# A change to a kernel

A Trainium2 kernel in Tile for eight cores. Each change is traced through the code before it is run; then its result is given, and at the end why.

## The inputs

From the reference program:

~~~python
kernel_name = 'mk_xattn_ffn_d2_seqx_r4_aa91db'
~~~

The reference program's inputs, by name, type and shape, before any split over the cores:

~~~text
x: bfloat16 [4, 512, 256]
ctx_1024: bfloat16 [4, 1024, 256]
L0_xattn_cos: bfloat16 [1024, 32]
L0_xattn_sin: bfloat16 [1024, 32]
L0_xattn_ln_lat_g: bfloat16 [256]
L0_xattn_ln_lat_b: bfloat16 [256]
L0_xattn_ln_ctx_g: bfloat16 [256]
L0_xattn_ln_ctx_b: bfloat16 [256]
L0_xattn_Wq: bfloat16 [256, 1024]
L0_xattn_Wkv: bfloat16 [256, 2048]
L0_xattn_Wo: bfloat16 [1024, 256]
L0_xattn_bo: bfloat16 [256]
L0_ffn_router_w: bfloat16 [8, 256]
L0_ffn_router_b: bfloat16 [8]
L0_ffn_expert_w: bfloat16 [8, 256, 256]
L0_ffn_expert_b: bfloat16 [8, 256]
L1_xattn_Wq: bfloat16 [256, 16, 64]
L1_xattn_bq: bfloat16 [16, 64]
L1_xattn_Wk: bfloat16 [256, 16, 64]
L1_xattn_bk: bfloat16 [16, 64]
L1_xattn_Wv: bfloat16 [256, 16, 64]
L1_xattn_bv: bfloat16 [16, 64]
L1_xattn_Wo: bfloat16 [16, 64, 256]
L1_xattn_bo: bfloat16 [256]
L1_ffn_Wq: bfloat16 [256, 512]
L1_ffn_Wk: bfloat16 [256, 512]
L1_ffn_Ws: bfloat16 [256, 40]
L1_ffn_Wd: bfloat16 [256, 40]
L1_ffn_Wv: bfloat16 [5, 256, 64]
L1_ffn_Wo: bfloat16 [5, 64, 256]
~~~

## The kernel

This version passes the check below. Parts that the changes do not touch are left out, as marked.

~~~python
import concourse.bass as bass
import concourse.tile as tile
from concourse import mybir
from concourse import replica_groups as RG
from concourse.masks import make_identity
BF = mybir.dt.bfloat16
F32 = mybir.dt.float32
U32 = mybir.dt.uint32
AF = mybir.ActivationFunctionType
ALU = mybir.AluOpType
AX = mybir.AxisListType
POOL = mybir.EngineType.Pool
EPS = 1e-5
CLIP_LO = 1.670170079024566e-05
CLIP_HI = 59874.14171519782
SAFE_LO, SAFE_HI = 1e-30, 1e25
def input_shard_spec():
    return {
        "x": (("core_a", "core_b"), "hbm", None),
        "ctx_1024": (("core_a", "core_b"), "hbm", None),
        "L0_xattn_cos": ("hbm", None),
        "L0_xattn_sin": ("hbm", None),
    }
def _route(arm, to_rank):
    node = getattr(arm, "node_id_4", 0)
    base = arm.logical - arm.logical % 8
    s = RG.logical_to_physical_core_id(arm.logical, node)
    d = RG.logical_to_physical_core_id(base + to_rank, node)
    a = RG.CoreAddress.from_physical(d)
    return dict(pid=a.pnc, routing_id=a.rid, dma_engine_mask=RG.get_dma_mask_from_physical(s, d))
def _engines(rank_from, rank_to):
    s = RG.logical_to_physical_core_id(rank_from, 0)
    d = RG.logical_to_physical_core_id(rank_to, 0)
    return bin(RG.get_dma_mask_from_physical(s, d)).count("1")
def kernel(tc, ins, outs):
    nc = tc.nc
    ins = {k: v[:] for k, v in ins.items()}
    PE, ACT, DVE, PL, SP = nc.tensor, nc.scalar, nc.vector, nc.gpsimd, nc.sync
# ... lines 39 to 41 left out
    with contextlib.ExitStack() as es:
        W = es.enter_context(tc.sbuf_pool(name="w", bufs=1))
        R = es.enter_context(tc.sbuf_pool(name="r", bufs=3))
        ps = es.enter_context(tc.psum_pool(name="ps", bufs=2))
        es.enter_context(tc.manual_schedule())
        def wt(name, shape, dt=BF, tag=None):
            return W.tile(shape, dt, name=name, tag=tag or name, bufs=1)
        def pm(name, tag):
            return ps.tile([128, 512], F32, name=name, tag=tag, bufs=1)
        def pmb(name, tag):
            return ps.tile([128, 1024], BF, name=name, tag=tag, bufs=1)
        vec = wt("vec", [32, 128])
        vrow, flat, r0 = {}, {}, 0
        for nm in ("L0_xattn_ln_ctx_g", "L0_xattn_ln_ctx_b", "L0_xattn_ln_lat_g", "L0_xattn_ln_lat_b", "L1_xattn_bq", "L1_xattn_bk", "L1_xattn_bv"):
# ... lines 56 to 59 left out
        vecl = wt("vecl", [24, 128])
        def vload(eng, nm):
            n = flat[nm].shape[0]
            if vrow[nm] < 8:
                eng.dma_start(out=vec[vrow[nm]:vrow[nm] + n, :], in_=flat[nm])
            else:
                eng.dma_start(out=vecl[vrow[nm] - 8:vrow[nm] - 8 + n, :], in_=flat[nm])
# ... lines 67 to 76 left out
        for nm in ("L0_xattn_ln_ctx_g", "L0_xattn_ln_ctx_b", "L0_xattn_ln_lat_g", "L0_xattn_ln_lat_b"):
# ... lines 78 to 85 left out
        def load_w(name, src, cols):
            t = wt(name, [128, 2, cols])
            SP.dma_start(out=t[:], in_=src.rearrange("(k p) f -> p k f", p=128))
            return t
# ... lines 90 to 97 left out
        for nm in ("L1_xattn_bk", "L1_xattn_bq", "L1_xattn_bv"):
# ... lines 99 to 109 left out
        wsd = wt("wsd", [128, 2, 80])
# ... lines 111 to 121 left out
        def late_weights():
            late["wq1"] = a = wt("wq1", [128, 2, 1024], tag="wq")
            SP.dma_start(out=a[:], in_=ins["L1_xattn_Wq"].rearrange("(k p) h f -> p k (h f)", p=128))
            late["wo1"] = b = wt("wo1", [128, 8, 256], tag="wks")
            SP.dma_start(out=b[:], in_=ins["L1_xattn_Wo"].rearrange("(n a) k f -> (a k) n f", a=2))
        gat = wt("gat", [128, 8, 2, 256])
        ident = wt("ident", [128, 128])
# ... lines 129 to 144 left out
        tri = wt("tri", [128, 5, 5])
        PL.memset(tri[:], 1.0)
        PL.affine_select(out=tri[:], in_=tri[:], compare_op=ALU.is_gt, fill=0.0, base=0, pattern=[[1, 5], [-1, 5]], channel_multiplier=0)
        def keep_warm(n, tag, bufs=1):
            if bufs == 1:
                wu = pm("wu", tag)[:]
            else:
                wu = ps.tile([128, 2, 512], F32, name="wu", tag=tag, bufs=bufs)[:, 0, :]
            for _ in range(n):
                PE.matmul(wu, wz[:, 0:128], wz[:], start=True, stop=True)
# ... lines 155 to 175 left out
        def send(dst, src):
            s = cc.sems[sem_no[0]]
            sem_no[0] += 1
            for arm in tc.SwitchCoreId([POOL], n=128):
                cc.remote_dma(dst[:], src[:], remote_sem=s, **_route(arm, (arm.logical % 8) ^ 1))
            pending.append((dst, s))
        def recv(dst):
            while any(d is dst for d, _ in pending):
                d, s = pending.popleft()
                cc.wait_inc(s, _engines(0, 1), acquire=[d[:]])
        def rsqrt(var, n, name, scale=1.0, eps=0):
            y = R.tile([128, n], F32, name=name + "y", tag=f"ny{n}")
            ACT.activation(out=y[:], in_=var, func=AF.Ln, scale=scale, bias=epsc[:, eps:eps + 1])
            ACT.activation(out=y[:], in_=y[:], func=AF.Exp, scale=-0.5)
            return y
        def stats(mv, src, n):
            for i in range(n):
                st = R.tile([128, 6], F32, name="st", tag="st", bufs=4)
                DVE.bn_stats(out=st[:], in_=src(i))
                DVE.bn_aggr(out=mv[:, i, :], in_=st[:])
        def ln_gen(src, name, res, lag=True):
            mv = R.tile([128, 1, 2], F32, name=name + "mv", tag="mv1")
            stats(mv, lambda i: src, 1)
            yield NEXT
            r = rsqrt(mv[:, :, 1], 1, name)
            if lag:
                yield NEXT
            xn = R.tile([128, 256], BF, name=name + "xn", tag="xn")
            DVE.tensor_scalar(out=xn[:], in0=src, scalar1=mv[:, 0, 0:1], scalar2=r[:, 0:1], op0=ALU.subtract, op1=ALU.mult)
            res.append(xn)
            yield 0
        def transpose2(xn, tag):
            p = pmb("pT", tag)
            for k in range(2):
                PE.transpose(p[:, k * 128:(k + 1) * 128], xn[:, k * 128:(k + 1) * 128], ident[:])
            return p
        def evac2(p):
            t = R.tile([128, 2, 128], BF, name="xnT", tag="xnT")
            DVE.tensor_copy(t[:], p[:, 0:256].rearrange("p (k t) -> p k t", k=2))
            return t
# ... lines 216 to 229 left out
        def vcol(nm, k):
            return vc[:, vrow[nm] + k:vrow[nm] + k + 1]
        wks = wt("wks", [128, 2, 1024], tag="wks")
        def swap_halves(hf, e0, e1):
            cols = slice(hf * 512, (hf + 1) * 512)
            for q, eng in ((0, e0), (1, e1)):
                for k in range(2):
                    o = wks[:, k, cols].rearrange("p (h t f) -> p h t f", t=2, f=32)[:, :, q, :]
                    i_ = wkv0[:, k, cols].rearrange("p (h t f) -> p h t f", t=2, f=32)[:, :, 1 - q, :]
                    eng(o, i_)
        lnx = []
        for i in range(2):
            lnx.append(R.tile([128, 256], BF, name="ln", tag="xn"))
# ... lines 243 to 245 left out
        pr = ps.tile([128, 2, 1024], BF, name="pr", tag="sc", bufs=2)
# ... lines 247 to 263 left out
        pl_ = ps.tile([128, 2, 1024], BF, name="pl", tag="sc", bufs=2)
# ... lines 265 to 272 left out
        def flush():
            while evq:
                evq.popleft()[1]()
        def nb():
            banks.append(banks.pop(0))
            t = banks[-1]
            while any(b == t for b, _ in evq):
                evq.popleft()[1]()
            return t
        def k0_task(pr_):
            t = []
            for i, w_ in enumerate((wkv0, wks)):
# ... lines 285 to 288 left out
                def ev(i=i, p_=p_):
                    t.append(R.tile([128, 512], BF, name=f"t{i}", bufs=2))
                    DVE.tensor_tensor(out=t[i][:], in0=p_[:], in1=ropeT[:, i, :], op=ALU.mult)
                    if i == 1:
                        (DVE if pr_ < 2 else PL).tensor_tensor(out=k0o[pr_ // 2][:, pr_ % 2, :], in0=t[0][:], in1=t[1][:], op=ALU.add)
                        if pr_ % 2 == 1:
                            send(k0r[pr_ // 2], k0o[pr_ // 2])
# ... lines 296 to 301 left out
        def q0_task(g):
            tag = nb()
            p = pm("pq0", tag)
            for j in range(2):
                pr_ = 2 * g + j
                for k in range(2):
                    PE.matmul(p[:, j * 256:(j + 1) * 256], wq0[:, k, pr_ * 128:(pr_ + 1) * 128], latT[:, k, :], start=(k == 0), stop=(k == 1))
            evq.append((tag, lambda: ACT.copy(q0[g][:], p[:].rearrange("p (j t) -> p j t", j=2))))
            yield 0.53
        def copier():
            return ACT.copy if side[0] == "A" else DVE.tensor_copy
        def v_task(dst, rem, lhs, w, off, hh, engs):
            for i in range(4):
                tag = nb()
                p = pm("pv_", tag)
                for k in range(2):
                    PE.matmul(p[:], lhs(k)[:, i * 128:(i + 1) * 128], w[:, k, off + hh * 512:off + (hh + 1) * 512], start=(k == 0), stop=(k == 1))
                def ev(i=i, p=p):
                    (engs or copier())(dst[hh][:, i, :, 0:64], p[:].rearrange("p (h f) -> p h f", f=64))
                    if i == 3:
                        send(rem[hh], dst[hh])
                evq.append((tag, ev))
                yield 0.53
        NEXT = "next slot"
        held = {}
        lanes = {"chain": deque(), "bulk": deque()}
        tasks = {}
        class Task:
            def __init__(self, name, gen, lane):
                self.gen, self.lane, self.done, self.name, self.flushed = gen, lane, False, name, False
                tasks[name] = self
                lanes[lane].append(self)
        def step(lane):
            q = lanes[lane]
            while q:
                try:
                    c = next(q[0].gen)
                    held[lane] = c == NEXT
                    return c
                except StopIteration:
                    q[0].done = True
                    q.popleft()
            return None
        def is_done(nm):
            if nm[0] == "k":
                return nm[1] in qready if isinstance(nm, tuple) else tasks[nm].done
            if isinstance(nm, tuple):
                return tasks[f"chain1_{nm[1]}"].done
            return tasks[nm].done
        def ensure(names):
            for nm in names:
                if isinstance(nm, tuple):
                    for _ in range(200):
                        if is_done(nm):
                            break
                        step("chain")
                    assert is_done(nm), nm
            names = [nm for nm in names if not isinstance(nm, tuple)]
            names = [nm for nm in names if not tasks[nm].flushed]
            for nm in names:
                t = tasks[nm]
                n = 0
                while not t.done:
                    step(t.lane)
                    n += 1
                    assert n < 200, nm
            if any(tasks[nm].lane == "bulk" for nm in names):
                flush()
                for t in tasks.values():
                    t.flushed = t.done
        class Slot:
            def __init__(self, scores, cols, clip, pv, post, needs, needs_pv, rv=()):
                self.scores, self.cols, self.clip, self.pv, self.post = scores, cols, clip, pv, post
                self.needs, self.needs_pv, self.rv = needs, needs_pv, rv
                self.s = self.P = self.post2 = None
        def emit_scores(sl):
            ensure(sl.needs)
            sl.s = ps.tile([128, 2, 512], F32, name="s", tag="sc", bufs=2)
            sl.scores(sl.s)
        def emit_exp(sl):
            sl.P = R.tile([128, 2, 512], BF, name="P", tag="P", bufs=4)
            n = sl.cols
            ACT.activation(out=sl.P[:, :, 0:n], in_=sl.s[:, :, 0:n], func=AF.Exp, scale=0.125)
        def emit_clip(sl):
            if sl.clip:
                DVE.tensor_scalar(out=sl.P[:], in0=sl.P[:], scalar1=CLIP_LO, scalar2=CLIP_HI, op0=ALU.max, op1=ALU.min)
        def chain_step():
            if held.get("chain"):
                held["chain"] = False
            else:
                step("chain")
        def pipeline(slots, events, rate, stop):
            N = stop
            def at(n, f):
                if 0 <= n < N:
                    f(slots[n])
            def pv(sl):
                ensure(sl.needs_pv)
                sl.pv(sl.P)
            def post(sl):
                if sl.post:
                    sl.post()
            emit_scores(slots[0])
            emit_scores(slots[1])
            for m in range(0, N, 2):
                for n in (m, m + 1):
# ... lines 408 to 411 left out
                flush()
                for t in tasks.values():
                    t.flushed = t.done
                at(m - 2, pv)
                chain_step()
# ... lines 417 to 423 left out
                for _ in range(k - k // 2):
                    step("bulk")
                chain_step()
                at(m, emit_clip)
                at(m + 1, emit_clip)
                emit_scores(slots[m + 2])
                emit_scores(slots[m + 3])
                for _ in range(k // 2):
                    step("bulk")
                chain_step()
        on = [[wt(f"on{L}_{t}", [128, 16, 64]) for t in range(2)] for L in range(2)]
        normed = set()
        rcs = [[wt(f"rcs{L}_{t}", [128, 16 if L < 2 else 8], F32) for t in range(2)] for L in range(3)]
        def check_sums(rc, n):
            ok = R.tile([128, 16], F32, name="ok", bufs=1)[:, 0:n]
            DVE.tensor_scalar(out=ok, in0=rc, scalar1=SAFE_LO, scalar2=None, op0=ALU.is_ge)
            DVE.scalar_tensor_tensor(out=ok, in0=rc, scalar=SAFE_HI, in1=ok, op0=ALU.is_le, op1=ALU.mult)
            okr = R.tile([128, 1], BF, name="okr", bufs=2)
            DVE.tensor_reduce(out=okr[:], in_=ok, axis=AX.X, op=ALU.min)
            return okr
        def count_ok(okr, tag):
            p = pm("pok", tag)
            PE.matmul(p[0:1, 0:1], okr[:], onec[:], start=True, stop=True)
            return p
        def flag_bad(p):
            flag = R.tile([1, 1], I32, name="flag", bufs=2)
            DVE.tensor_scalar(out=flag[:], in0=p[0:1, 0:1], scalar1=127.5, scalar2=None, op0=ALU.is_lt)
            return flag
        def load_flag(flag):
            return nc.values_load(flag[:], min_val=0, max_val=1)
        def safe_head(q, ks, vs, dst, tags, tagT):
            nb_ = len(ks)
            sc_ = [pm(f"ss{i}", tags[i]) for i in range(nb_)]
            mx = R.tile([128, 2], F32, name="smx", bufs=1)
            for i in range(nb_):
                w = 512 // len(ks[i])
                for c, k in enumerate(ks[i]):
                    PE.matmul(sc_[i][:, c * w:(c + 1) * w], q, k, start=True, stop=True)
                DVE.tensor_reduce(out=mx[:, i:i + 1], in_=sc_[i][:], axis=AX.X, op=ALU.max)
            if nb_ == 2:
                DVE.tensor_reduce(out=mx[:, 0:1], in_=mx[:], axis=AX.X, op=ALU.max)
            DVE.tensor_scalar(out=mx[:, 0:1], in0=mx[:, 0:1], scalar1=-0.125, scalar2=None, op0=ALU.mult)
            P = wt("sP", [128, 2, 512], tag="v0o0")
            for i in range(nb_):
                ACT.activation(out=P[:, i, :], in_=sc_[i][:], func=AF.Exp, scale=0.125, bias=mx[:, 0:1])
            pT = pmb("spT", tagT)
            for b in range(4 * nb_):
                PE.transpose(pT[:, b * 128:(b + 1) * 128], P[:, b // 4, (b % 4) * 128:(b % 4 + 1) * 128], ident[:])
            PT = wt("sPT", [128, 1024], tag="v0o1")
            DVE.tensor_copy(PT[:, 0:512 * nb_], pT[:, 0:512 * nb_])
            o = pm("so", tags[0])
            for b in range(4 * nb_):
                PE.matmul(o[:, 0:65], PT[:, b * 128:(b + 1) * 128], vs[b], start=(b == 0), stop=(b == 4 * nb_ - 1))
            DVE.reciprocal(out=mx[:, 1:2], in_=o[:, 64:65])
            DVE.tensor_scalar(out=dst, in0=o[:, 0:64], scalar1=mx[:, 1:2], scalar2=None, op0=ALU.mult)
        def padded_q():
            qz = wt("qz", [128, 2, 128], tag="cn")
            DVE.memset(qz[:], 0.0)
            return qz
        def pad_q(qz, q, j):
            for h in range(2):
                rows = slice(64 * h, 64 * h + 64)
                DVE.tensor_copy(qz[rows, h, :], q[rows, bass.ds(j, 1), :].rearrange("p a t -> p (a t)"))
        def safe1(t, xo):
# ... lines 488 to 497 left out
            oT = R.tile([128, 8, 128], BF, name="oT", tag="oT", bufs=1)
# ... lines 499 to 504 left out
        def attn_slots(L, order, q, ko, kr, vo, vr, kneed, vneed):
# ... lines 506 to 510 left out
            for pair, t, g in order:
                def scores(s, pair=pair, t=t, g=g):
                    kt = (kr if g else ko)[pair // 2]
                    if g:
                        recv(kt)
                    for i in range(4):
                        for h in range(2):
                            rows = slice(64 * h, 64 * h + 64)
                            PE.matmul(s[:, h, i * 128:(i + 1) * 128], kt[rows, pair % 2, i * 128:(i + 1) * 128], q(pair, t)[rows], start=True, stop=True)
                def pv(P, pair=pair, t=t, g=g):
                    key = (pair // 2, t)
                    first = key not in banks
                    if first:
                        banks[key] = ps.tile([128, 4, 65], F32, name="o", tag="o", bufs=1)
                    o = banks[key]
                    vt = (vr if g else vo)[pair // 4]
                    if g:
                        recv(vt)
                    left[key] -= 1
                    for i in range(4):
                        for h in range(2):
                            PE.matmul(o[:, 2 * (pair % 2) + h, :], P[:, h, i * 128:(i + 1) * 128], vt[:, i, (pair % 4) * 2 + h, :], start=first and i == 0 and h == 0, stop=(g == 1 and i == 3), skip_group_check=True)
                def post(pair=pair, t=t):
                    key = (pair // 2, t)
                    if left[key] or (L, t, pair // 2) in normed:
                        return
                    normed.add((L, t, pair // 2))
                    o = banks[key]
                    rc = rcs[L][t][:, 4 * (pair // 2):4 * (pair // 2) + 4]
                    DVE.reciprocal(out=rc, in_=o[:, :, 64])
                    DVE.tensor_tensor(out=on[L][t][:, 4 * (pair // 2):4 * (pair // 2) + 4, :], in0=o[:, :, 0:64], in1=rc.unsqueeze(2).to_broadcast([128, 4, 64]), op=ALU.mult)
# ... lines 542 to 562 left out
        def oproj(L, t, wo, bias, resid, tagT, tagO, res):
            oT = R.tile([128, 8, 128], BF, name="oT", tag="oT", bufs=1)
            po = None
            for g in range(4):
                while (L, t, g) not in normed:
                    yield 0.0
                if L == 1 and g == 3:
                    okr = check_sums(rcs[1][t][:], 16)
                p = pmb("oTp", tagT)
                for j in range(2):
                    pr_ = 2 * g + j
                    PE.transpose(p[:, j * 128:(j + 1) * 128], on[L][t][:, 2 * pr_:2 * pr_ + 2, :].rearrange("p h f -> p (h f)"), ident[:])
                if L == 1 and g == 3:
                    cnt = count_ok(okr, "m2")
                yield 0.14
                DVE.tensor_copy(oT[:, 2 * g:2 * g + 2, :], p[:, 0:256].rearrange("p (k t) -> p k t", k=2))
                if tagO != tagT or g == 3:
                    if L == 1 and g == 3:
                        flag = flag_bad(cnt)
                    if po is None:
                        po = pm("po", tagO)
                        PE.matmul(po[:, 0:256], ones[:], bias()[:], start=True, stop=False)
                    for k in (range(2 * g, 2 * g + 2) if tagO != tagT else range(8)):
                        PE.matmul(po[:, 0:256], oT[:, k, :], wo()[:, k, :], start=False, stop=(k == 7))
                    yield 0.3 if tagO != tagT else NEXT
            xo = R.tile([128, 256], F32, name="xo", tag="xres", bufs=4)
            DVE.tensor_tensor(out=xo[:], in0=po[:, 0:256], in1=resid(), op=ALU.add)
            res.append(xo)
            if L == 1:
                bad = load_flag(flag)
                with tc.If(bad != 0, preferred_fallthrough_block=False):
                    safe1(t, xo)
        x1, x2, x3 = [[], []], [[], []], [[], []]
        def moe(t):
# ... lines 597 to 609 left out
            lg = R.tile([128, 8], F32, name="lg")
            DVE.tensor_copy(lg[:], pl[:, 0:8])
            mx = R.tile([128, 8], F32, name="mx")
            DVE.max(out=mx[:], in_=lg[:])
            nm_ = R.tile([128, 1], F32, name="nm")
            DVE.tensor_scalar(out=nm_[:], in0=mx[:, 0:1], scalar1=-1.0, scalar2=None, op0=ALU.mult)
            ix = R.tile([128, 8], U32, name="ix")
            DVE.max_index(out=ix[:], in_max=mx[:], in_values=lg[:])
            ixf = R.tile([128, 1], F32, name="ixf")
            DVE.tensor_copy(ixf[:], ix[:, 0:1])
            yield NEXT
            ex = R.tile([128, 8], F32, name="ex")
            sm = R.tile([128, 1], F32, name="sm")
# ... lines 623 to 625 left out
            cwb = R.tile([128, 8], BF, name="cwb")
# ... lines 627 to 630 left out
            cwT = R.tile([8, 128], BF, name="cwT")
# ... lines 632 to 652 left out
            x2_ = R.tile([128, 256], F32, name=nm + "x2", tag="xres", bufs=4)
# ... lines 654 to 674 left out
            def ev():
                if side[0] == "A":
                    ACT.activation(out=k1o[pr_ // 2][:, pr_ % 2, :], in_=p[:], func=AF.Identity, bias=vcol("L1_xattn_bk", pr_))
                else:
                    DVE.tensor_scalar(out=k1o[pr_ // 2][:, pr_ % 2, :], in0=p[:], scalar1=vcol("L1_xattn_bk", pr_), scalar2=None, op0=ALU.add)
                if pr_ % 2 == 1:
                    send(k1r[pr_ // 2], k1o[pr_ // 2])
# ... lines 682 to 705 left out
        def chain0(t):
            yield from oproj(0, t, lambda: wo0, lambda: bo0, lambda: xin[:, t, :], "m0", "m1", x1[t])
            yield from moe(t)
            yield from q1_gen(t)
        bo1v = wt("bo1v", [1, 256])
        def bias1_task():
            bvb = wt("bvb", [128, 8])
            DVE.tensor_copy(bvb[:], vc[:, vrow["L1_xattn_bv"]:vrow["L1_xattn_bv"] + 8])
            tag = nb()
            p = pm("pbo", tag)
            for k in range(8):
                PE.matmul(p[0:1, 0:256], bvb[:, k:k + 1], late["wo1"][:, k, :], start=(k == 0), stop=(k == 7))
            evq.append((tag, lambda: DVE.tensor_tensor(out=bo1v[:], in0=p[0:1, 0:256], in1=bo1[:], op=ALU.add)))
            yield 1.05
        qf = {}
        qready = set()
        dgs = {}
        def dgt(t):
            big = wt(f"dg{t}", [128, 6, 5, 128], tag="AB"[t])
            sm_ = [wt(f"dg{t}_{i}", [128, 5, 128], tag=f"k0o{2 * t + i}") for i in range(2)]
            dgs[t] = lambda h: big[:, h] if h < 6 else sm_[h - 6][:]
            return dgs[t]
        mo = [wt(f"mo{t}", [128, 8, 5], F32) for t in range(2)]
        def top2(l, out, name, eng):
            n = l.shape[1]
            G, E = (R.tile([128, 16, 5, 5], BF, name=name + c, tag="G", bufs=2)[:, 0:n] for c in "GE")
            other = l.unsqueeze(2).to_broadcast([128, n, 5, 5])
            me = l.unsqueeze(3).to_broadcast([128, n, 5, 5])
            DVE.tensor_tensor(out=G, in0=other, in1=me, op=ALU.is_gt)
            DVE.tensor_tensor(out=E, in0=other, in1=me, op=ALU.is_equal)
            eng.tensor_tensor(out=E, in0=E, in1=tri[:].unsqueeze(1).to_broadcast([128, n, 5, 5]), op=ALU.mult)
            eng.tensor_tensor(out=G, in0=G, in1=E, op=ALU.add)
            rk = R.tile([128, n, 5], F32, name=name + "rk", tag=f"rk{n}", bufs=1)
            if eng is DVE:
                DVE.reduce_sum(out=rk[:], in_=G, axis=AX.X)
            else:
                eng.tensor_tensor(out=rk[:], in0=G[:, :, :, 0], in1=G[:, :, :, 1], op=ALU.add)
                for i in range(2, 5):
                    eng.tensor_tensor(out=rk[:], in0=rk[:], in1=G[:, :, :, i], op=ALU.add)
                for _ in range(4):
                    yield 0
            DVE.tensor_scalar(out=out, in0=rk[:], scalar1=1.5, scalar2=None, op0=ALU.is_lt)
        def ffn_gen(t, tb):
            nm = f"f{t}"
            xr = []
            yield from ln_gen(x3[t][0][:], nm, xr, t == 0)
            p = transpose2(xr[0], "m0")
            if t == 0:
                yield 0
            xT = evac2(p)
            if t == 0:
                yield 0
            pk = pm(nm + "pk", "m1")
            for j in range(4):
                for k in range(2):
                    PE.matmul(pk[:, j * 128:(j + 1) * 128], wkf[:, k, j * 128:(j + 1) * 128], xT[:, k, :], start=(k == 0), stop=(k == 1))
            pg = pm(nm + "pg", "m0")
            for k in range(2):
                PE.matmul(pg[:, 0:80], xT[:, k, :], wsd[:, k, :], start=(k == 0), stop=(k == 1))
            pq = pm(nm + "pq", "m2")
            for j in range(4):
                for k in range(2):
                    PE.matmul(pq[:, j * 128:(j + 1) * 128], wqf[:, k, j * 128:(j + 1) * 128], xT[:, k, :], start=(k == 0), stop=(k == 1))
            px = pg[:, 128:448]
            for k in range(2):
                PE.matmul(px, xT[:, k, :], wvf[:, k].rearrange("p e f -> p (e f)"), start=(k == 0), stop=(k == 1))
            if t == 0:
                yield NEXT
            ACT.copy(kfo[t][:], pk[:].rearrange("p (j t) -> p j t", j=4))
            send(kfr[t], kfo[t])
            gl = R.tile([128, 2, 8, 5], F32, name="gl")
            DVE.tensor_copy(gl[:], pg[:, 0:80].rearrange("p (a h e) -> p a h e", a=2, e=5))
            qf[t] = wt(f"qf{t}", [128, 4, 128], tag=f"q0_{t}")
            DVE.tensor_copy(qf[t][:], pq[:].rearrange("p (j t) -> p j t", j=4))
            qready.add(t)
            sg = R.tile([128, 8, 5], F32, name="sg")
            ACT.activation(out=sg[:], in_=gl[:, 0], func=AF.Exp, scale=-1.0)
            xv = R.tile([128, 5, 64], BF, name="xv", bufs=2)
            ACT.copy(xv[:], px.rearrange("p (e f) -> p e f", e=5))
            yield 0
            mv_ = R.tile([128, 8, 5], F32, name="mv_")
            ge = PL if t == 0 else DVE
            if t == 0:
                both = R.tile([128, 16, 5], F32, name="both", bufs=1)
                yield from top2(gl[:].rearrange("p a h e -> p (a h) e"), both[:], nm + "vo", ge)
                DVE.tensor_copy(mv_[:], both[:, 0:8])
                DVE.tensor_copy(mo[t][:], both[:, 8:16])
            else:
                yield from top2(gl[:, 0], mv_[:], nm + "v", ge)
            DVE.tensor_scalar(out=sg[:], in0=sg[:], scalar1=1.0, scalar2=None, op0=ALU.add)
            DVE.reciprocal(out=sg[:], in_=sg[:])
            wv = R.tile([128, 8, 5], BF, name="wv")
            ge.tensor_tensor(out=wv[:], in0=sg[:], in1=mv_[:], op=ALU.mult)
            yield 0
            tmp = R.tile([128, 5, 8, 64], BF, name="tmpv", bufs=1)
            for e in (4, 3, 0, 1, 2):
                (PL if e >= 3 else DVE).tensor_tensor(out=tmp[:, e], in0=xv[:, e, :].unsqueeze(1).to_broadcast([128, 8, 64]), in1=wv[:, :, e].unsqueeze(2).to_broadcast([128, 8, 64]), op=ALU.mult)
                if t == 0 and e < 3:
                    yield 0
            if t == 1:
                yield from top2(gl[:, 1], mo[t][:], nm + "o", ge)
            else:
                yield 0
            dg = dgt(t)
            def diag(eng, h):
                if eng is PL:
                    PL.tensor_tensor(out=dg(h), in0=ident[:].unsqueeze(1).to_broadcast([128, 5, 128]), in1=mo[t][:, h, :].unsqueeze(2).to_broadcast([128, 5, 128]), op=ALU.mult)
                else:
                    for e in range(5):
                        eng.tensor_scalar(out=dg(h)[:, e, :], in0=ident[:], scalar1=mo[t][:, h, e:e + 1], scalar2=None, op0=ALU.mult)
            if t == 1:
                diag(PL, 2)
            yield 0
            pvv = pm(nm + "pvv", "m0")
            for e in range(5):
                PE.matmul(pvv[:], ident[:], tmp[:, e].rearrange("p h f -> p (h f)"), start=(e == 0), stop=(e == 4))
            if t == 0:
                yield NEXT
            DVE.tensor_copy(vfo[t][:, :, 0:64], pvv[:].rearrange("p (h f) -> p h f", f=64))
            send(vfr[t], vfo[t])
            if t == 0:
                for h in range(8):
                    diag(PL, h)
            else:
                diag(PL, 3)
                for h in (0, 1, 6):
                    diag(DVE, h)
                yield 0
                for h in (4, 5):
                    diag(PL, h)
        def late_diag():
            for h in (7,):
                for e in range(5):
                    ACT.mul(dgs[1](h)[:, e, :], ident[:], mo[1][:, h, e:e + 1])
        def chain1(t, tagO, tb):
            yield from oproj(1, t, lambda: late["wo1"], lambda: bo1v, lambda: x2[t][0][:], "m0", "m1", x3[t])
            yield from ffn_gen(t, tb)
        fbank = {}
        def ffn_slot(units):
            def scores(s):
                for u, (pair, t, kh) in enumerate(units):
                    recv(kfr[kh])
                    for i, kt in enumerate((kfo[kh], kfr[kh])):
                        for h in range(2):
                            rows = slice(64 * h, 64 * h + 64)
                            c = (2 * u + i) * 128
                            PE.matmul(s[:, h, c:c + 128], kt[rows, pair, :], qf[t][rows, pair, :], start=True, stop=True)
            def bank(pair, t):
                key = t if pair < 3 else 2
                return key, (2 * pair if pair < 3 else 2 * t)
            def pv(P):
                for u, (pair, t, kh) in enumerate(units):
                    key, c = bank(pair, t)
                    first = key not in fbank
                    if first:
                        fbank[key] = ps.tile([128, 6, 65], F32, name=f"fo{key}", tag=("o", "m2", "m1")[key], bufs=1)
                    o = fbank[key]
                    recv(vfr[kh])
                    for i, vt in enumerate((vfo[kh], vfr[kh])):
                        for h in range(2):
                            b = (2 * u + i) * 128
                            PE.matmul(o[:, c + h, :], P[:, h, b:b + 128], vt[:, 2 * pair + h, :], start=first and i == 0 and h == 0, stop=(kh == 1 and i == 1), skip_group_check=True)
            need = [("k", kh) for _, _, kh in units] + [("k", t) for _, t, _ in units]
            return Slot(scores, 256 * len(units), False, pv, None, need, [("v", kh) for _, _, kh in units])
        def ffn_norm(t):
            for key, c, h0, n in ((t, 0, 0, 6), (2, 2 * t, 6, 2)):
                o = fbank[key]
                rc = rcs[2][t][:, h0:h0 + n]
                DVE.reciprocal(out=rc, in_=o[:, c:c + n, 64])
                DVE.tensor_tensor(out=nf[t][:, h0:h0 + n, :], in0=o[:, c:c + n, 0:64], in1=rc.unsqueeze(2).to_broadcast([128, n, 64]), op=ALU.mult)
        nf = [wt(f"nf{t}", [128, 8, 64]) for t in range(2)]
        zrow = wt("zrow", [1, 384])
        PL.memset(zrow[:], 0.0)
        yout = wt("yout", [128, 2, 256])
        def mixed(t, tag):
            p = pm(f"pcT{t}", tag)
            PE.matmul(p[:, 0:384], zrow[:, 0:128], zrow[:, 0:384], start=True, stop=False, skip_group_check=True)
            return p
        def mix(p, t, heads):
            for h in heads:
                w, d = nf[t][:, h, :], dgs[t](h)
                last = h == heads[-1]
                PE.matmul(p[0:64, 0:256], w, d[:, 0:2, :].rearrange("p e t -> p (e t)"), start=False, stop=last, skip_group_check=True)
                PE.matmul(p[64:128, 0:256], w, d[:, 2:4, :].rearrange("p e t -> p (e t)"), start=False, stop=last, skip_group_check=True)
                PE.matmul(p[0:64, 256:384], w, d[:, 4, :], start=False, stop=last, skip_group_check=True)
        def safe_ffn(t):
            qz = padded_q()
            with tc.For_i(0, 4, 1) as j:
                pad_q(qz, qf[t], j)
                for h in range(2):
                    ks = [[kt[kh][:, bass.ds(j, 1), :].rearrange("p a s -> p (a s)") for kh in range(2) for kt in (kfo, kfr)]]
                    vs = [vt[kh][:, bass.ds(2 * j + h, 1), :].rearrange("p a f -> p (a f)") for kh in range(2) for vt in (vfo, vfr)]
                    safe_head(qz[:, h, :], ks, vs, nf[t][:, bass.ds(2 * j + h, 1), :].rearrange("p a f -> p (a f)"), ("o",), "m0")
            p = mixed(t, "m0")
            mix(p, t, range(8))
            project(t, p, "o")
        def project(t, p, tag):
            cT = R.tile([128, 3, 128], BF, name="cT")
            ACT.copy(cT[:, 0:2, :], p[:, 0:256].rearrange("p (b t) -> p b t", b=2))
            DVE.tensor_copy(cT[0:64, 2, :], p[0:64, 256:384])
            po = pm("pfo", tag)
            for b in range(3):
                n = 128 if b < 2 else 64
                PE.matmul(po[:, 0:256], cT[0:n, b, :], wof[0:n, b, :], start=(b == 0), stop=(b == 2))
            DVE.tensor_tensor(out=yout[:, t, :], in0=po[:, 0:256], in1=x3[t][0][:], op=ALU.add)
        def ffn_out(t):
            s = cc.sems[16 + t]
            for arm in tc.SwitchCoreId([POOL], n=128):
                cc.remote_dma(gat[:, arm.logical % 8, t, :], yout[:, t, :], remote_sem=s, **_route(arm, 0))
        def out_store(t):
            total = sum(_engines(r, 0) for r in range(8))
            for arm in tc.SwitchCoreId([POOL], n=128):
                if arm.logical % 8 == 0:
                    cc.wait_inc(cc.sems[16 + t], total, acquire=[gat[:, :, t, :]])
            SP.dma_start(out=outs[0].rearrange("b (h p n) f -> p (b h) n f", h=2, n=2)[:, :, t, :], in_=gat[:, :, t, :])
# ... lines 921 to 923 left out
        for _ in q0_task(0):
# ... lines 925 to 927 left out
        def v0_task(hh, engs):
            return v_task(v0o, v0r, lambda k: ctxnTk[k], wkv0, 1024, hh, engs)
        def v1_task(hh, engs):
            return v_task(v1o, v1r, lambda k: ctxT["t"][:, k, :], wv1, 0, hh, engs)
        def late_task():
            late_weights()
            yield 0
        def set_banks(l):
            banks[:] = l
        set_banks(["m0", "m1", "m2"])
        for nm, g in [("v0_0", v0_task(0, None)), ("k0_2", k0_task(2)), ("k0_3", k0_task(3)), ("q0_1", q0_task(1)),
                      ("k0_4", k0_task(4)), ("q0_2", q0_task(2)), ("k0_5", k0_task(5)), ("v0_1", v0_task(1, ACT.copy)),
                      ("k0_6", k0_task(6)), ("k0_7", k0_task(7)), ("q0_3", q0_task(3)), ("late", late_task()),
                      ("moew", moe_w_task()), ("ctxT", ctxT_task())]:
# ... lines 942 to 951 left out
        slots = attn_slots(0, order0, lambda p, t: q0[p // 2][:, p % 2, t * 128:(t + 1) * 128], k0o, k0r, v0o, v0r,
                           lambda p, t: [f"k0_{p | 1}", f"q0_{p // 2}"], lambda p: [f"v0_{p // 4}"])
# ... lines 954 to 958 left out
        def at_L0B():
            set_banks(["m2"])
            Task("chain0_0", chain0(0), "chain")
            for nm, g in [("k1_0", k1_task(0)), ("k1_1", k1_task(1)), ("v1_0", v1_task(0, None)), ("k1_2", k1_task(2)), ("k1_3", k1_task(3)),
                          ("k1_4", k1_task(4)), ("k1_5", k1_task(5)), ("v1_1", v1_task(1, None)), ("k1_6", k1_task(6)), ("k1_7", k1_task(7)),
                          ("bias1", bias1_task())]:
                Task(nm, g, "bulk")
        def at_L1A():
            Task("chain0_1", chain0(1), "chain")
        def at_L1B():
            Task("chain1_0", chain1(0, "m0", "m0"), "chain")
            Task("chain1_1", chain1(1, "m1", "m1"), "chain")
        events = {14: [lambda: ensure(["k0_7", "late"]), at_L0B], 20: [at_L1A], 40: [at_L1B]}
        pipeline(slots, events, lambda n: 18 if n == 0 else 4 if n < 14 else 2, 62)
        def ex(n):
            emit_exp(slots[n])
        def sco(n):
            emit_scores(slots[n])
        def pv(n):
            ensure(slots[n].needs_pv)
            slots[n].pv(slots[n].P)
            if slots[n].post:
                slots[n].post()
        def chain():
            step("chain")
        ensure(["chain1_0"])
        ex(62)
        pv(60)
        chain()
        pv(61)
        chain()
        ex(63)
        pv(62)
        sco(64)
        ex(64)
        pv(63)
        chain()
        sco(65)
        ex(65)
        chain()
        pv(64)
        chain()
        chain()
        keep_warm(2, "m2")
        chain()
        sco(66)
        ex(66)
        pv(65)
        sco(67)
        ex(67)
        pv(66)
        chain()
        chain()
        sco(68)
        ex(68)
        sco(69)
        ex(69)
        chain()
        sco(70)
        ex(70)
        sco(71)
        ex(71)
        late_diag()
        keep_warm(4, "m0")
        pv(67)
        chain()
        pv(68)
        ffn_norm(0)
        for n in (69, 70, 71):
            pv(n)
        ffn_norm(1)
        okr = [check_sums(rcs[2][t][:], 8) for t in range(2)]
        p0 = mixed(0, "m0")
        mix(p0, 0, range(8))
        cnt = count_ok(okr[0], "o")
        flag = flag_bad(cnt)
        project(0, p0, "o")
        p1 = mixed(1, "m2")
        mix(p1, 1, (0, 1, 6, 2, 3, 4, 5, 7))
        bad = load_flag(flag)
        with tc.If(bad != 0, preferred_fallthrough_block=True):
            safe_ffn(0)
        ffn_out(0)
        cnt = count_ok(okr[1], "o")
        flag = flag_bad(cnt)
        project(1, p1, "m1")
        bad = load_flag(flag)
        with tc.If(bad != 0, preferred_fallthrough_block=True):
            safe_ffn(1)
        ffn_out(1)
        out_store(0)
        out_store(1)
~~~

## The check

Each version is built for the chip and then run in the instruction-level simulator with its race detector on. The run must end, and the outputs must be finite and agree with the reference within bounds. A version can fail by a data race, a semaphore race, a deadlock, NaN or inf, wrong values, a read of memory that it has not written, or a refusal by the build. The simulator fills memory that was never written with NaN and refuses most reads of bytes that still belong to an earlier tile. Tile gives a tile its slot at its first write; tiles of one tag take their slots in the order in which the code first writes them, while other ready work may be reordered; a deadlock over slots is found when the kernel is built.

## Change 1, to the kernel above

~~~diff
--- before.py
+++ after.py
@@ -379,7 +379,10 @@
             sl.s = ps.tile([128, 2, 512], F32, name="s", tag="sc", bufs=2)
             sl.scores(sl.s)
         def emit_exp(sl):
-            sl.P = R.tile([128, 2, 512], BF, name="P", tag="P", bufs=4)
+            if sl is slots[-1]:
+                sl.P = wt("Plast", [128, 2, 512], tag="wq")
+            else:
+                sl.P = R.tile([128, 2, 512], BF, name="P", tag="P", bufs=4)
             n = sl.cols
             ACT.activation(out=sl.P[:, :, 0:n], in_=sl.s[:, :, 0:n], func=AF.Exp, scale=0.125)
         def emit_clip(sl):
@@ -433,7 +436,7 @@
                 chain_step()
         on = [[wt(f"on{L}_{t}", [128, 16, 64]) for t in range(2)] for L in range(2)]
         normed = set()
-        rcs = [[wt(f"rcs{L}_{t}", [128, 16 if L < 2 else 8], F32) for t in range(2)] for L in range(3)]
+        rcs = [[wt(f"rcs{L}_{t}", [128, 16], F32) for t in range(2)] for L in range(2)]
         def check_sums(rc, n):
             ok = R.tile([128, 16], F32, name="ok", bufs=1)[:, 0:n]
             DVE.tensor_scalar(out=ok, in0=rc, scalar1=SAFE_LO, scalar2=None, op0=ALU.is_ge)
@@ -726,24 +729,17 @@
             dgs[t] = lambda h: big[:, h] if h < 6 else sm_[h - 6][:]
             return dgs[t]
         mo = [wt(f"mo{t}", [128, 8, 5], F32) for t in range(2)]
-        def top2(l, out, name, eng):
+        def top2(l, out, name):
             n = l.shape[1]
             G, E = (R.tile([128, 16, 5, 5], BF, name=name + c, tag="G", bufs=2)[:, 0:n] for c in "GE")
             other = l.unsqueeze(2).to_broadcast([128, n, 5, 5])
             me = l.unsqueeze(3).to_broadcast([128, n, 5, 5])
             DVE.tensor_tensor(out=G, in0=other, in1=me, op=ALU.is_gt)
             DVE.tensor_tensor(out=E, in0=other, in1=me, op=ALU.is_equal)
-            eng.tensor_tensor(out=E, in0=E, in1=tri[:].unsqueeze(1).to_broadcast([128, n, 5, 5]), op=ALU.mult)
-            eng.tensor_tensor(out=G, in0=G, in1=E, op=ALU.add)
+            DVE.tensor_tensor(out=E, in0=E, in1=tri[:].unsqueeze(1).to_broadcast([128, n, 5, 5]), op=ALU.mult)
+            DVE.tensor_tensor(out=G, in0=G, in1=E, op=ALU.add)
             rk = R.tile([128, n, 5], F32, name=name + "rk", tag=f"rk{n}", bufs=1)
-            if eng is DVE:
-                DVE.reduce_sum(out=rk[:], in_=G, axis=AX.X)
-            else:
-                eng.tensor_tensor(out=rk[:], in0=G[:, :, :, 0], in1=G[:, :, :, 1], op=ALU.add)
-                for i in range(2, 5):
-                    eng.tensor_tensor(out=rk[:], in0=rk[:], in1=G[:, :, :, i], op=ALU.add)
-                for _ in range(4):
-                    yield 0
+            DVE.reduce_sum(out=rk[:], in_=G, axis=AX.X)
             DVE.tensor_scalar(out=out, in0=rk[:], scalar1=1.5, scalar2=None, op0=ALU.is_lt)
         def ffn_gen(t, tb):
             nm = f"f{t}"
@@ -759,13 +755,13 @@
             for j in range(4):
                 for k in range(2):
                     PE.matmul(pk[:, j * 128:(j + 1) * 128], wkf[:, k, j * 128:(j + 1) * 128], xT[:, k, :], start=(k == 0), stop=(k == 1))
-            pg = pm(nm + "pg", "m0")
-            for k in range(2):
-                PE.matmul(pg[:, 0:80], xT[:, k, :], wsd[:, k, :], start=(k == 0), stop=(k == 1))
             pq = pm(nm + "pq", "m2")
             for j in range(4):
                 for k in range(2):
                     PE.matmul(pq[:, j * 128:(j + 1) * 128], wqf[:, k, j * 128:(j + 1) * 128], xT[:, k, :], start=(k == 0), stop=(k == 1))
+            pg = pm(nm + "pg", "m0")
+            for k in range(2):
+                PE.matmul(pg[:, 0:80], xT[:, k, :], wsd[:, k, :], start=(k == 0), stop=(k == 1))
             px = pg[:, 128:448]
             for k in range(2):
                 PE.matmul(px, xT[:, k, :], wvf[:, k].rearrange("p e f -> p (e f)"), start=(k == 0), stop=(k == 1))
@@ -773,49 +769,29 @@
                 yield NEXT
             ACT.copy(kfo[t][:], pk[:].rearrange("p (j t) -> p j t", j=4))
             send(kfr[t], kfo[t])
-            gl = R.tile([128, 2, 8, 5], F32, name="gl")
-            DVE.tensor_copy(gl[:], pg[:, 0:80].rearrange("p (a h e) -> p a h e", a=2, e=5))
             qf[t] = wt(f"qf{t}", [128, 4, 128], tag=f"q0_{t}")
             DVE.tensor_copy(qf[t][:], pq[:].rearrange("p (j t) -> p j t", j=4))
             qready.add(t)
+            gl = R.tile([128, 2, 8, 5], F32, name="gl")
+            DVE.tensor_copy(gl[:], pg[:, 0:80].rearrange("p (a h e) -> p a h e", a=2, e=5))
             sg = R.tile([128, 8, 5], F32, name="sg")
             ACT.activation(out=sg[:], in_=gl[:, 0], func=AF.Exp, scale=-1.0)
             xv = R.tile([128, 5, 64], BF, name="xv", bufs=2)
             ACT.copy(xv[:], px.rearrange("p (e f) -> p e f", e=5))
             yield 0
             mv_ = R.tile([128, 8, 5], F32, name="mv_")
-            ge = PL if t == 0 else DVE
-            if t == 0:
-                both = R.tile([128, 16, 5], F32, name="both", bufs=1)
-                yield from top2(gl[:].rearrange("p a h e -> p (a h) e"), both[:], nm + "vo", ge)
-                DVE.tensor_copy(mv_[:], both[:, 0:8])
-                DVE.tensor_copy(mo[t][:], both[:, 8:16])
-            else:
-                yield from top2(gl[:, 0], mv_[:], nm + "v", ge)
+            top2(gl[:, 0], mv_[:], nm + "v")
             DVE.tensor_scalar(out=sg[:], in0=sg[:], scalar1=1.0, scalar2=None, op0=ALU.add)
             DVE.reciprocal(out=sg[:], in_=sg[:])
             wv = R.tile([128, 8, 5], BF, name="wv")
-            ge.tensor_tensor(out=wv[:], in0=sg[:], in1=mv_[:], op=ALU.mult)
+            DVE.tensor_tensor(out=wv[:], in0=sg[:], in1=mv_[:], op=ALU.mult)
             yield 0
             tmp = R.tile([128, 5, 8, 64], BF, name="tmpv", bufs=1)
             for e in (4, 3, 0, 1, 2):
                 (PL if e >= 3 else DVE).tensor_tensor(out=tmp[:, e], in0=xv[:, e, :].unsqueeze(1).to_broadcast([128, 8, 64]), in1=wv[:, :, e].unsqueeze(2).to_broadcast([128, 8, 64]), op=ALU.mult)
-                if t == 0 and e < 3:
-                    yield 0
-            if t == 1:
-                yield from top2(gl[:, 1], mo[t][:], nm + "o", ge)
-            else:
-                yield 0
-            dg = dgt(t)
-            def diag(eng, h):
-                if eng is PL:
-                    PL.tensor_tensor(out=dg(h), in0=ident[:].unsqueeze(1).to_broadcast([128, 5, 128]), in1=mo[t][:, h, :].unsqueeze(2).to_broadcast([128, 5, 128]), op=ALU.mult)
-                else:
-                    for e in range(5):
-                        eng.tensor_scalar(out=dg(h)[:, e, :], in0=ident[:], scalar1=mo[t][:, h, e:e + 1], scalar2=None, op0=ALU.mult)
-            if t == 1:
-                diag(PL, 2)
-            yield 0
+            yield 0
+            if t == 0:
+                yield NEXT
             pvv = pm(nm + "pvv", "m0")
             for e in range(5):
                 PE.matmul(pvv[:], ident[:], tmp[:, e].rearrange("p h f -> p (h f)"), start=(e == 0), stop=(e == 4))
@@ -824,14 +800,24 @@
             DVE.tensor_copy(vfo[t][:, :, 0:64], pvv[:].rearrange("p (h f) -> p h f", f=64))
             send(vfr[t], vfo[t])
             if t == 0:
+                yield 0
+            top2(gl[:, 1], mo[t][:], nm + "o")
+            dg = dgt(t)
+            def diag(eng, h):
+                if eng is PL:
+                    PL.tensor_tensor(out=dg(h), in0=ident[:].unsqueeze(1).to_broadcast([128, 5, 128]), in1=mo[t][:, h, :].unsqueeze(2).to_broadcast([128, 5, 128]), op=ALU.mult)
+                else:
+                    for e in range(5):
+                        eng.tensor_scalar(out=dg(h)[:, e, :], in0=ident[:], scalar1=mo[t][:, h, e:e + 1], scalar2=None, op0=ALU.mult)
+            if t == 0:
                 for h in range(8):
                     diag(PL, h)
             else:
-                diag(PL, 3)
+                diag(PL, 2)
                 for h in (0, 1, 6):
                     diag(DVE, h)
                 yield 0
-                for h in (4, 5):
+                for h in (3, 4, 5):
                     diag(PL, h)
         def late_diag():
             for h in (7,):
@@ -841,6 +827,7 @@
             yield from oproj(1, t, lambda: late["wo1"], lambda: bo1v, lambda: x2[t][0][:], "m0", "m1", x3[t])
             yield from ffn_gen(t, tb)
         fbank = {}
+        rcf = wt("rcf", [128, 16], F32)
         def ffn_slot(units):
             def scores(s):
                 for u, (pair, t, kh) in enumerate(units):
@@ -870,7 +857,7 @@
         def ffn_norm(t):
             for key, c, h0, n in ((t, 0, 0, 6), (2, 2 * t, 6, 2)):
                 o = fbank[key]
-                rc = rcs[2][t][:, h0:h0 + n]
+                rc = rcf[:, 8 * t + h0:8 * t + h0 + n]
                 DVE.reciprocal(out=rc, in_=o[:, c:c + n, 64])
                 DVE.tensor_tensor(out=nf[t][:, h0:h0 + n, :], in0=o[:, c:c + n, 0:64], in1=rc.unsqueeze(2).to_broadcast([128, n, 64]), op=ALU.mult)
         nf = [wt(f"nf{t}", [128, 8, 64]) for t in range(2)]
@@ -895,10 +882,7 @@
                 for h in range(2):
                     ks = [[kt[kh][:, bass.ds(j, 1), :].rearrange("p a s -> p (a s)") for kh in range(2) for kt in (kfo, kfr)]]
                     vs = [vt[kh][:, bass.ds(2 * j + h, 1), :].rearrange("p a f -> p (a f)") for kh in range(2) for vt in (vfo, vfr)]
-                    safe_head(qz[:, h, :], ks, vs, nf[t][:, bass.ds(2 * j + h, 1), :].rearrange("p a f -> p (a f)"), ("o",), "m0")
-            p = mixed(t, "m0")
-            mix(p, t, range(8))
-            project(t, p, "o")
+                    safe_head(qz[:, h, :], ks, vs, nf[t][:, bass.ds(2 * j + h, 1), :].rearrange("p a f -> p (a f)"), ("o",), "m1")
         def project(t, p, tag):
             cT = R.tile([128, 3, 128], BF, name="cT")
             ACT.copy(cT[:, 0:2, :], p[:, 0:256].rearrange("p (b t) -> p b t", b=2))
@@ -981,25 +965,28 @@
                 slots[n].post()
         def chain():
             step("chain")
+        def to_norm():
+            while step("chain") != 0.0 or not tasks["chain1_0"].done:
+                pass
         ensure(["chain1_0"])
         ex(62)
         pv(60)
-        chain()
+        to_norm()
         pv(61)
-        chain()
         ex(63)
         pv(62)
         sco(64)
         ex(64)
         pv(63)
+        keep_warm(2, "m2")
         chain()
         sco(65)
         ex(65)
         chain()
         pv(64)
         chain()
+        keep_warm(4, "m2")
         chain()
-        keep_warm(2, "m2")
         chain()
         sco(66)
         ex(66)
@@ -1008,11 +995,12 @@
         ex(67)
         pv(66)
         chain()
-        chain()
         sco(68)
         ex(68)
         sco(69)
         ex(69)
+        chain()
+        keep_warm(3, "m0")
         chain()
         sco(70)
         ex(70)
@@ -1027,24 +1015,21 @@
         for n in (69, 70, 71):
             pv(n)
         ffn_norm(1)
-        okr = [check_sums(rcs[2][t][:], 8) for t in range(2)]
+        okr = check_sums(rcf[:], 16)
         p0 = mixed(0, "m0")
         mix(p0, 0, range(8))
-        cnt = count_ok(okr[0], "o")
-        flag = flag_bad(cnt)
-        project(0, p0, "o")
-        p1 = mixed(1, "m2")
-        mix(p1, 1, (0, 1, 6, 2, 3, 4, 5, 7))
+        flag = flag_bad(count_ok(okr, "o"))
         bad = load_flag(flag)
         with tc.If(bad != 0, preferred_fallthrough_block=True):
             safe_ffn(0)
+            safe_ffn(1)
+            p = mixed(0, "m0")
+            mix(p, 0, range(8))
+        p1 = mixed(1, "m2")
+        mix(p1, 1, (0, 1, 6, 2, 3, 4, 5, 7))
+        project(0, p0, "o")
         ffn_out(0)
-        cnt = count_ok(okr[1], "o")
-        flag = flag_bad(cnt)
         project(1, p1, "m1")
-        bad = load_flag(flag)
-        with tc.If(bad != 0, preferred_fallthrough_block=True):
-            safe_ffn(1)
         ffn_out(1)
         out_store(0)
         out_store(1)
~~~

### Trace

1. Hunks in order.
- `emit_exp`: the last slot's P becomes `wt("Plast", [128, 2, 512], tag="wq")`; the others keep tag "P", bufs 4.
- `rcs`: two layers only; `rcf = wt("rcf", [128, 16], F32)` is added in a later hunk.
- `top2`: loses `eng` and its yields, all on DVE.
- `ffn_gen`: pq (m2) before pg (m0); `gl` copied after `qf`; plain `top2` calls; the second `top2`, `dgt`, the definition of `diag` and t = 1's `diag(PL, 2)` move behind `send(vfr[t], vfo[t])`; the yields are regrouped.
- `ffn_norm`: sums go to `rcf[:, 8 * t + h0:...]`.
- `safe_ffn`: loses its mixed/mix/project; tagT goes from "m0" to "m1".
- Tail schedule: `to_norm`, and keep_warm calls on m2, m2, m0.
- End: one check of 16 sums, one If holding both safe_ffn calls and a new `p = mixed(0, "m0")`; `project(0, p0, "o")` moves behind the If.

2. Plast. `slots` is a name of the kernel function, bound before the pipeline call, so the closure resolves. Tag "wq" holds wq1: 2·1024·2 = 4096 bytes per partition; Plast needs 2·512·2 = 2048. wq1's reader q1_gen is left out, but chain0 runs it, and the chain lane is a queue in which chain0_0 and chain0_1 precede chain1_0. `ensure(["chain1_0"])` comes before any of `ex(62)` to `ex(71)`, so the q1 matmuls are already issued when Plast is written. The exp writes columns 0:n, with n equal to 256·units, and pv reads that same range. This closes.

3. Is `top2` still a generator? Its only yields were in the removed branch, so the new body is a plain function, and the callers write `top2(...)` without `yield from`. It executes. `mv_` is written before `wv` reads it, and `mo[t]` before the diags. Tag rk8 has bufs 1: the first rk is read by its own is_lt before the second is written. G and E have two bufs, and the second pair follows the first pair's last read in DVE order. All operands are in SBUF with legal dtypes.

4. ffn_gen banks for t = 1, one chain step at a time. After ln_gen, one step runs pT (m0), evac2, pk (m1), pq (m2), pg (m0) and px, then the copies of pk, pq, gl and xv, ending at `yield 0`. pT is read by evac2 before pg takes m0. `pg[:, 0:80]` and px at 128:448 share a bank: px's start clears the bank's bits but no data, and pg's group is already finished, as before. Next step: top2 and wv. Next: tmp. Next: pvv (m0), its copy, the send, top2, and diag 2, 0, 1, 6. Last: diag 3, 4, 5. `late_diag` covers head 7. Every head of `dg(h)` is written.

5. Could `to_norm` spin or overrun? `step` returns the yielded value, and 0 equals 0.0. chain1_0 is done, so the loop ends at the first zero. chain1_1's oproj gives `yield 0.0` while (1, 1, g) is not normed, and pv(61) to pv(63) are still to come. attn_slots' ordering is partly left out; the tail's pv(63) before the next chain() suggests that group 3 is normed there. The loop should stop at that wait.

6. keep_warm on m2. The first call comes after pv(63) and before the step that does `count_ok(okr, "m2")`, so m2's earlier tile, chain1_0's pq, is already read. Then chain writes pok; the following chain does `flag_bad(cnt)`; the third finishes oproj and starts ln_gen. The second keep_warm comes after that, so pok is read. Two more chain steps reach pq on m2. The call with 3 on m0 falls after the tmp step: pg is read, pvv not yet allocated. The call with 4 on m0 comes after pvv's copy. No tile is pending in any of these cases.

7. rcf. ffn_norm(0) writes columns 0:6 and 6:8; ffn_norm(1) writes 8:14 and 14:16. `check_sums(rcf[:], 16)` reads all 16 after both. `ok` is [128, 16]. Closed by those indices. The space change is nil: two tiles of 32 bytes go, one of 64 comes.

8. safe_ffn's banks. fo0 is in "o", fo1 in "m2", fo2 in "m1", all read by ffn_norm(0) and (1). pok on "o" is read by flag_bad ahead of the If. "so" reuses "o" after the reduction and exp have read ss0. spT on m1 is free. Running safe_ffn twice reuses qz, sP and sPT in order, each read before the next write.

9. The end, on bank m0 (tag "m0", bufs=1). Order in the code:
   a. `p0 = mixed(0, "m0")` and `mix(p0, 0, range(8))` write p0.
   b. Inside the If: `p = mixed(0, "m0")` runs `pm("pcT0", "m0")`, a second tile of the same one-slot tag, first written by the zrow matmul.
   c. After the If: `project(0, p0, "o")` reads `p0[:, 0:256]` and `p0[0:64, 256:384]`.
Question: can p get the slot? A tile's release depends on all its accessors, and p0's include the two copies in project. p's first write therefore waits for those copies.

10. Can project run before the If? An If is scheduled as one unit, and the copies stand behind it in the code, on ACT and DVE, under `manual_schedule`. safe_head in the If uses both engines as well, so on those queues the If's block precedes the copies. In the passing code the question did not arise: `project(0, p0, "o")` stood before the If, so p0 was finished when safe_ffn's own `mixed(t, "m0")` took the bank; for t = 1 that tile also followed p0's reads. Now the write of p needs project, and project follows the block that contains p. The cycle does not depend on whether the branch is taken, because slots are assigned while the code is being scheduled.

11. Does aliasing rescue it? The intent is plainly that p refills the bank and project reads it under the name p0. But p is a separate tile object and nothing hands it to project. If the slot were given anyway, p0's read would hit bytes now owned by p. The slot rule comes first, and it is a cycle.

12. Remaining places: `mixed(1, "m2")` follows fo1's reads, `project(0, p0, "o")` takes "o" after pok, and `project(1, p1, "m1")` takes m1 after fo2. These close.

13. Weighing: steps 2 to 8 and 12 leave no fault. Steps 9 and 10 give a certain one on every schedule: the one-buffer tag m0 is requested inside the If while p0 still awaits a reader behind the If. The forecast is a slot deadlock found at build. A read of another tile's bytes is the lesser alternative, should the builder allow the takeover.

Verdict before the run: it deadlocks (chance of passing: 6 in 100).

### Result

The version deadlocked.

~~~text
concourse.bass_interp.DeadlockException: Deadlock detected!
Tile pcT0_5154 (needed by I-5025, BassTileConditionalBlock from kernel.py::1023) is waiting for a slot of tag 'm0' of pool 'ps' (bufs=1); all of that tag's slots are held by pcT0_4981.
If the tiles on a line above must be live at the same time, raise bufs= for their tag or give some of them another tag.
Core 0, ins I-5181, InstMatmult from kernel.py::869 deadlocked waiting for instruction I-5025, BassTileConditionalBlock from kernel.py::1023 to start in instruction I-5181
Core 0, ins I-5182, InstMatmult from kernel.py::875 deadlocked waiting for instruction I-5129, InstTensorScalarPtr from kernel.py::481 to complete in instruction I-5182
Core 0, ins I-5182, InstMatmult from kernel.py::875 deadlocked waiting for instruction I-5181, InstMatmult from kernel.py::869 to start in instruction I-5182
Core 0, ins I-5183, InstMatmult from kernel.py::876 deadlocked waiting for instruction I-5129, InstTensorScalarPtr from kernel.py::481 to complete in instruction I-5183
Core 0, ins I-5183, InstMatmult from kernel.py::876 deadlocked waiting for instruction I-5181, InstMatmult from kernel.py::869 to start in instruction I-5183
Core 0, ins I-5183, InstMatmult from kernel.py::876 deadlocked waiting for instruction I-5182, InstMatmult from kernel.py::875 to start in instruction I-5183
Core 0, ins I-5184, InstMatmult from kernel.py::877 deadlocked waiting for instruction I-5129, InstTensorScalarPtr from kernel.py::481 to complete in instruction I-5184
Core 0, ins I-5184, InstMatmult from kernel.py::877 deadlocked waiting for instruction I-5182, InstMatmult from kernel.py::875 to start in instruction I-5184
Core 0, ins I-5184, InstMatmult from kernel.py::877 deadlocked waiting for instruction I-5181, InstMatmult from kernel.py::869 to start in instruction I-5184
Core 0, ins I-5184, InstMatmult from kernel.py::877 deadlocked waiting for instru
~~~

## Trying a fix

Steps 9 and 10 found this fault: pcT0_5154, requested by the conditional block I-5025 (line 1023), waits for the one slot of tag m0, held by pcT0_4981, which is p0, whose reader `project(0, p0, "o")` stands behind the block.

~~~diff
--- before.py
+++ after.py
@@ -1024,6 +1024,6 @@
             safe_ffn(0)
             safe_ffn(1)
-            p = mixed(0, "m0")
-            mix(p, 0, range(8))
+            PE.matmul(p0[:, 0:384], zrow[:, 0:128], zrow[:, 0:384], start=True, stop=False, skip_group_check=True)
+            mix(p0, 0, range(8))
         p1 = mixed(1, "m2")
         mix(p1, 1, (0, 1, 6, 2, 3, 4, 5, 7))
~~~

The branch now requests no tile of tag m0; it clears and refills p0, which `project` reads on either path. The zrow matmul covers columns 0:384 on all partitions before heads 0 to 7 accumulate. The safe heads use only o and m1, both free by then. Steps 2 to 8 hold by recount. The remaining risk is a race hidden behind the build failure, or one tied to left-out lines; it looks small. Chance of passing: 86 in 100.

The patched version passed the check.

The pass confirms that the build orders the block once it requests no second m0 tile. It does not show that the branch was taken, so its refilled values may be untested, and the patched version was not run on a chip. The patch cures the fault and keeps the whole change. Projecting p0 ahead of the `If` and again inside it should also do, though that was not run, and it gives back the moved `project`. The forecast's recount of steps 2 to 8 partly rested on left-out lines.

## Why change 1 failed

The message names the tile that waits and the tile that holds the slot. A tile of a one-slot tag gets the slot only once the holder's last access has been ordered ahead of it, and an `If` is scheduled as one unit, so the whole block waits with it. The last accesses of p0 are the copies in `project`, which are ordered behind that block, so neither can go first. The wait arises while the instructions are ordered, whichever way the branch would go.

Before the change `project(0, p0, "o")` stood before the `If`, and each `safe_ffn` projected its own pcT.

On a chip. The build stops while the instructions are being ordered, so no program exists and nothing reaches a chip.

The trace in hindsight. The forecast was right. Steps 9 and 10 decided it and hold. Step 11's doubt, whether the second tile might simply take over the bank, is settled: it waits.

The patched version keeps all the code of steps 2 to 8 and 12, and it passed. Steps 2, 5 and 6 rested in part on left-out lines (q1_gen, attn_slots); the pass shows no fault there, though it does not prove each reading of those lines.

To carry over. When a tile's last access stands behind a Tile `If` and `manual_schedule` keeps it there, check whether the `If` asks for another tile of the same tag while all of that tag's slots are held by such tiles, with one buffer or more: the block then waits for a slot that only a later instruction frees.
